# A change to a kernel

A Trainium2 kernel in Tile. Each change is traced through the code before it is run; then its result is given, and at the end why.

## The kernel

This version passes the check below. Parts that the changes do not touch are left out, as marked.

~~~python
import itertools
import math
from contextlib import ExitStack
import numpy as np
import concourse.bass as bass
import concourse.tile as tile
from concourse import mybir
from concourse._compat import with_exitstack
from concourse.masks import make_identity
F32 = mybir.dt.float32
AF = mybir.ActivationFunctionType
ALU = mybir.AluOpType
AX = mybir.AxisListType
PSUM = bass.MemoryType.PSUM
P = 128
D = 256
T = 1024
NT = T // P
# ... lines 19 to 21 left out
NH, HD, DR = 16, 16, 32
NPAIR = NH // 2
KD = HD + DR
VW = HD + 1
SCALE = 1.0 / math.sqrt(HD + DR)
QS = -SCALE
LOW, HIGH = 1e-30, 1e10
TURN = 1e17
DEPTH, HEADS, DH, WINDOW = 2, 8, 64, 128
INNER = HEADS * DH
HID = int(D * 4 * 2 / 3)
HCH = [(i, min(P, HID - i)) for i in range(0, HID, P)]
NHC = len(HCH)
CH = 512
NCH = T // CH
class Evacuate:
    def __init__(self, nc, pattern):
        self.nc, self.pattern, self.n = nc, pattern, 0
    def __call__(self, out, in_):
# ... lines 41 to 44 left out
        else:
            self.nc.scalar.copy(out, in_)
# ... lines 47 to 74 left out
):
    nc = tc.nc
    B = x.shape[0]
    const = ctx.enter_context(tc.tile_pool(name="const", bufs=1))
    dram = ctx.enter_context(tc.tile_pool(name="dram", bufs=1, space=bass.MemoryType.DRAM))
    ident = const.tile([P, P], F32, name="ident")
    make_identity(nc, ident)
    half = const.tile([P, 16], F32, name="half")
    nc.gpsimd.memset(half, -0.5)
    x2d = [dram.tile([P, NT, D], F32, tag=f"x2d{b}", name=f"x2d{b}") for b in range(B)]
# ... lines 85 to 88 left out
    def norm_some(xt, n, dst, off, wide, tag, small, psum, evac, b):
# ... lines 90 to 92 left out
            nc.vector.bn_stats(st, xt[:, t, :])
            nc.vector.bn_aggr(mv[:, t, :], st)
        ve = small.tile([P, n], F32, tag="ve", name=f"ve{b}")
        nc.vector.tensor_scalar(ve, mv[:, :, 1], EPS, None, ALU.add)
        rstd = small.tile([P, n], F32, tag="rstd", name=f"rstd{b}")
        rsqrt(rstd, ve, n)
        for g in range(n // 4):
            xn = wide.tile([P, 4, D], F32, tag=tag, name=f"xn{b}_{g}")
            for i in range(4):
                t = 4 * g + i
                nc.vector.tensor_scalar(
                    xn[:, i, :], xt[:, t, :], mv[:, t, 0:1], rstd[:, t : t + 1], ALU.subtract, ALU.mult
                )
            for c in range(2):
                ps = psum.tile([P, 512], F32, tag="mm", name=f"psn{b}_{g}_{c}")
                for i in range(4):
                    nc.tensor.transpose(ps[:, i * P : (i + 1) * P], xn[:, i, c * P : (c + 1) * P], ident)
                evac(dst[:, c, off + g * 512 : off + (g + 1) * 512], ps)
    def mla(ctx: ExitStack, verdict):
        wp = ctx.enter_context(tc.tile_pool(name="w_mla", bufs=1))
        p1 = ctx.enter_context(tc.tile_pool(name="p1", bufs=1))
        even = ctx.enter_context(tc.tile_pool(name="even", bufs=1))
        xp = ctx.enter_context(tc.tile_pool(name="x_mla", bufs=3))
        odd = ctx.enter_context(tc.tile_pool(name="odd", bufs=1))
        late = ctx.enter_context(tc.tile_pool(name="late", bufs=1))
        small = ctx.enter_context(tc.tile_pool(name="small1", bufs=2))
        pscore = ctx.enter_context(tc.tile_pool(name="pscore", bufs=2, space=PSUM))
        pacc = ctx.enter_context(tc.tile_pool(name="pacc", bufs=1, space=PSUM))
        psum = ctx.enter_context(tc.tile_pool(name="psum1", bufs=2, space=PSUM))
        of = (even, odd)
        on_v, on_a = Evacuate(nc, "v"), Evacuate(nc, "a")
        HALF = [slice(n * 512, (n + 1) * 512) for n in range(2)]
        def load_x(b):
            xt = xp.tile([P, NT, D], F32, tag="x", name=f"x{b}")
            for g in range(2):
                nc.sync.dma_start(
                    xt[:, 4 * g : 4 * g + 4, :],
# ... lines 130 to 135 stand in the diff
        wqrope = wp.tile([P, 2, DR], F32, name="wqrope")
        wkrope = wp.tile([P, DR], F32, name="wkrope")
        nc.scalar.dma_start(wqrope, W_q_rope.rearrange("(c p) d -> p c d", p=P))
        nc.scalar.dma_start(wkrope, W_k_rope)
        tab = wp.tile([P, 2, T], F32, name="tab")
        nc.scalar.dma_start(tab, rope_tab)
        wqnat = wp.tile([P, 2, D], F32, name="wqnat")
        nc.sync.dma_start(wqnat, W_q.rearrange("(c p) d -> p c d", p=P))
        wknat = wp.tile([P, D], F32, name="wknat")
        nc.sync.dma_start(wknat, W_k_up)
        wv = wp.tile([P, D], F32, name="wv")
        nc.sync.dma_start(wv, W_v_up)
        wout = late.tile([P, 2, D], F32, name="wout")
        nc.sync.dma_start(wout, W_o.rearrange("(c p) d -> p c d", p=P))
        wqr = wp.tile([P, 2, P], F32, name="wqr")
        wkr = wp.tile([P, 1, P], F32, name="wkr")
        HR = DR // 2
        for dst, src, plain in ((wqr, wqrope, (1, 1, 0, 0)), (wkr, wkrope.unsqueeze(1), (1, 0, 1, 0))):
            for n, same in enumerate(plain):
                for a in range(2):
# ... lines 156 to 172 stand in the diff
            nc.gpsimd.memset(t[:, :, : NH * VW].rearrange("p t (h d) -> p t h d", d=VW)[..., HD:], 1.0)
            nc.gpsimd.memset(t[:, :, NH * VW :], 1.0)
            vs.append(t)
        ers = [late.tile([P, 1280 + 2048 * c], F32, name=f"er{c}") for c in range(2)]
        most = wp.tile([P, B * 12], F32, name="most")
        least = wp.tile([P, B * 12], F32, name="least")
# ... lines 179 to 184 stand in the diff
                b = self.b
                if part == 0:
                    if n == 0:
                        self.found = []
                    self.mv = small.tile([P, 4, 2], F32, tag="mv", name=f"mv{b}_{n}")
                mv = self.mv
                st = small.tile([P, 2, 6], F32, tag="bnst", name=f"bnst{b}_{n}_{part}")
                for i in range(2):
                    nc.vector.bn_stats(st[:, i], self.x[:, 4 * n + 2 * part + i, :])
                for i in range(2):
                    nc.vector.bn_aggr(mv[:, 2 * part + i, :], st[:, i])
                if part == 0:
                    return
                ve = small.tile([P, 4], F32, tag="ve", name=f"ve{b}_{n}")
                nc.vector.tensor_scalar(ve, mv[:, :, 1], EPS, None, ALU.add)
                rstd = small.tile([P, 4], F32, tag="rstd", name=f"rstd{b}_{n}")
                rsqrt(rstd, ve, 4)
                self.found.append((mv, rstd))
            def normalise(self, n, part):
                mv, rstd = self.found[n]
                if part == 0:
                    if n == 0:
                        self.xn = []
                    self.xn.append(p1.tile([P, 4, D], F32, tag="xn", name=f"xn{self.b}_{n}", bufs=3))
                xn = self.xn[n]
                for i in (2 * part, 2 * part + 1):
                    nc.vector.tensor_scalar(
                        xn[:, i, :], self.x[:, 4 * n + i, :], mv[:, i, 0:1], rstd[:, i : i + 1],
                        ALU.subtract, ALU.mult,
                    )
            def turn(self, n):
                if n == 0:
                    self.xnT = p1.tile([P, 2, T], F32, tag="xnT", name=f"xnT{self.b}")
# ... lines 218 to 269 stand in the diff
                )
# ... lines 271 to 284 stand in the diff
                if q0 == kb * P:
                    nc.gpsimd.affine_select(
                        out=er[:, :P], in_=er[:, :P], pattern=[[1, P]],
                        compare_op=ALU.is_ge, fill=0.0, base=0, channel_multiplier=-1,
                    )
            def start(self):
                b = self.b
# ... lines 292 to 338 stand in the diff
                    self.onat[:, 4 * c : 4 * c + 4, 4 * g : 4 * g + 4, :], ps[:, :, :, :HD],
# ... lines 340 to 400 stand in the diff
        line, done = [], []
        with tc.manual_schedule(engines={E.PE, E.DVE, E.Activation, E.Pool}):
            for b in range(B + 1):
                for step in range(len(units) if b < B else 9):
# ... lines 405 to 425 stand in the diff
        nc.vector.tensor_scalar(ok[:, 1, :], least, 1 / TURN, None, ALU.is_ge)
        verdict.add(ok.rearrange("p m n -> p (m n)"), "turn")
    ST = CH // P
    NF = HID // P
    FULL = NF * P
    REST = HID - FULL
    def local(ctx: ExitStack, verdict):
        wa = ctx.enter_context(tc.tile_pool(name="w_att", bufs=1))
        small = ctx.enter_context(tc.tile_pool(name="small3", bufs=4))
        px = ctx.enter_context(tc.tile_pool(name="l_x", bufs=3))
        pxT = ctx.enter_context(tc.tile_pool(name="l_xT", bufs=2))
        p1 = ctx.enter_context(tc.tile_pool(name="l1", bufs=1))
        p2 = ctx.enter_context(tc.tile_pool(name="l2", bufs=2))
        ppair = [ctx.enter_context(tc.tile_pool(name="pair0", bufs=1, space=PSUM))]
        psum = ctx.enter_context(tc.tile_pool(name="psum3", bufs=3, space=PSUM))
        ppair.append(ctx.enter_context(tc.tile_pool(name="pair1", bufs=1, space=PSUM)))
        pacc = ctx.enter_context(tc.tile_pool(name="pacc3", bufs=1, space=PSUM))
        evac = Evacuate(nc, "a")
        ones = p1.tile([P, 32], F32, name="ones_l")
        nc.gpsimd.memset(ones, 1.0)
        rest_hid = p1.tile([P, CH], F32, name="rest_hid")
        nc.gpsimd.memset(rest_hid, 0.0)
        nc.gpsimd.memset(rest_hid[32:64], 1.0)
        stats = p1.tile([P, 2, B * DEPTH * NT], F32, name="stats")
        xs = [dram.tile([P, NT, D], F32, tag=f"xs{b}", name=f"xs{b}") for b in range(B)]
        ys = [dram.tile([T + 1, D], F32, tag=f"y{i}", name=f"y{i}") for i in range(3)]
        zero = p1.tile([1, P], F32, name="zero")
        nc.gpsimd.memset(zero, 0.0)
        for y in ys:
            nc.sync.dma_start(y[0:1, P:], zero)
        H = DH // 2
        def load_attention(l):
            w = {}
            w["qkv"] = wa.tile([P, 2, 3 * INNER], F32, tag="qkv", name=f"l_qkv{l}")
            nc.sync.dma_start(w["qkv"], wqkv[l].rearrange("(c p) e -> p c e", p=P))
            for name, src in (("cos", xpos_cos), ("sin", xpos_sin)):
                w[name] = wa.tile([P, NT, 2, DH], F32, tag=name, name=f"l_{name}{l}")
                nc.scalar.dma_start(w[name], src)
                f = wa.tile([P, 2, DH], F32, tag=f"f{name}", name=f"l_f{name}{l}")
                for i, sc_ in enumerate((q_scale, k_scale)):
# ... lines 466 to 470 left out
                nc.vector.tensor_tensor(
                    w[name], w[name], f.unsqueeze(1).to_broadcast([P, NT, 2, DH]), ALU.mult
                )
            return w
        def load_o(l):
            w = wa.tile([P, 4, D], F32, tag="o", name=f"l_o{l}")
# ... lines 477 to 484 left out
        def load_mlp(l):
# ... lines 486 to 488 left out
            w["2"] = wa.tile([P, NF + 1, D], F32, tag="2", name=f"l_2{l}")
# ... lines 490 to 508 left out
            with nc.allow_non_contiguous_dma(reason="columns of biases, once"):
# ... lines 510 to 521 left out
        def load_x2(b, n):
            xt = p1.tile([P, ST, D], F32, tag="x2", name=f"x2_{b}_{n}")
            nc.sync.dma_start(xt, x2d[b][:, ST * n : ST * n + ST])
            return xt
        def statistics(t, key):
# ... lines 527 to 532 left out
            nc.vector.tensor_scalar(ve, mv[:, :, 1], EPS, None, ALU.add)
# ... lines 534 to 536 left out
        def normalise(t, found):
            mv, rstd = found
            for i in range(ST):
                nc.vector.tensor_scalar(
                    t[:, i, :], t[:, i, :], mv[:, i, 0:1], rstd[:, i : i + 1], ALU.subtract, ALU.mult
                )
        def turn(dst, off, t, key, w=None):
            for c in range(2):
                ps = psum.tile([P, CH], F32, tag="mm", name=f"pst{key}_{c}")
                for i in range(ST):
                    nc.tensor.transpose(ps[:, i * P : (i + 1) * P], t[:, i, c * P : (c + 1) * P], ident)
                if w is None:
                    evac(dst[:, c, off : off + CH], ps)
                else:
                    nc.scalar.activation(
                        dst[:, c, off : off + CH], ps, AF.Identity, scale=w["gain"][:, c : c + 1],
                        bias=w["shift"][:, c : c + 1],
                    )
        def stream(b, l):
            xs_ = px.tile([P, NT, D], F32, tag="xs", name=f"xs{b}_{l}")
            parts = [slice(ST * n, ST * n + ST) for n in range(NCH)]
            for part in parts:
                nc.sync.dma_start(xs_[:, part], (xs if l else x2d)[b][:, part])
            yield
            if l == 0:
                found = [statistics(xs_[:, part], f"s{b}_{n}") for n, part in enumerate(parts)]
            yield
            if l == 0:
                for part, f in zip(parts, found):
                    normalise(xs_[:, part], f)
            yield
            xT = pxT.tile([P, 2, T + 1], F32, tag="xT", name=f"xT{b}_{l}")
            nc.gpsimd.memset(xT[:, 1, 0:1], 0.0)
            for n in range(NCH):
                turn(xT, 1 + n * CH, xs_[:, parts[n]], f"s{b}_{l}_{n}")
                yield xs_, xT
        qT = p1.tile([P, 4, T], F32, name="qT")
        pairs = [pool.tile([P, 4, 2 * P], F32, name=f"pair{i}") for i, pool in enumerate(ppair)]
# ... lines 575 to 577 left out
        class Pass:
            def __init__(self, n, l, b, w, x_, xT):
                self.n, self.l, self.b, self.w, self.x_, self.xT = n, l, b, w, x_, xT
                self.y = ys[n % 3]
                self.hs, self.rot, self.vs, self.kTs, self.pts, self.oTs = {}, {}, {}, {}, {}, {}
# ... lines 583 to 586 left out
            def qk(self, i):
# ... lines 588 to 599 left out
                nc.vector.tensor_tensor(t1, qk, A[:, i].unsqueeze(2).to_broadcast([P, 2, HEADS, DH]), ALU.mult)
                t2 = p1.tile([P, 2, HEADS, DH], F32, tag="t2", name=f"t2{key}")
                for lo, hi in ((0, H), (H, 0)):
                    nc.vector.tensor_tensor(
                        t2[:, :, :, lo : lo + H], qk[:, :, :, hi : hi + H],
                        S[:, i, :, lo : lo + H].unsqueeze(2).to_broadcast([P, 2, HEADS, H]), ALU.mult,
                    )
                ss = small.tile([P, 2, HEADS], F32, tag="ss", name=f"ss{key}")
                nc.vector.tensor_reduce(ss, sq, AX.X, ALU.add)
# ... lines 609 to 611 left out
                nc.gpsimd.tensor_tensor(t1, t1, t2, ALU.add)
                nc.gpsimd.tensor_tensor(t1, t1, rn.unsqueeze(3).to_broadcast([P, 2, HEADS, DH]), ALU.mult)
                self.rot[i] = t1
            def v(self, i):
                key = self.key(i)
                pv = psum.tile([P, INNER], F32, tag="mm", name=f"pv{key}")
# ... lines 618 to 623 left out
            def transposes(self, i):
                key = self.key(i)
                self.kTs[i] = p1.tile([P, 4, P], F32, tag="kT", name=f"kT{key}", bufs=2)
                r = self.rot.pop(i)
                for n, dst in ((0, qT[:, :, i * P : (i + 1) * P]), (1, self.kTs[i])):
                    ps = psum.tile([P, 4, P], F32, tag="mm", name=f"psq{key}_{n}")
                    flat = r[:, n].rearrange("p h d -> p (h d)")
                    for c in range(4):
                        nc.tensor.transpose(ps[:, c, :], flat[:, c * P : (c + 1) * P], ident)
                    evac(dst, ps)
            def scores(self, i):
                n = 2 if i + 1 < NT else 1
                kT = self.kTs.pop(i)
                self.pts[i] = []
                for g in range(2):
                    key = f"{self.key(i)}_{g}"
                    flat = next(turns)
                    for c in range(2):
                        for j in range(2):
                            rows = slice(64 * j, 64 * j + DH)
                            for t in range(4):
                                keys = slice(32 * t, 32 * t + 32)
                                q0, q1 = 32 * t, min(32 * t + 32 + P, n * P)
                                nc.tensor.matmul(
                                    flat[keys, 2 * j + c, q0:q1], kT[rows, 2 * g + c, keys],
                                    qT[rows, 2 * g + c, i * P + q0 : i * P + q1], start=True, stop=True,
                                )
                    pt = p1.tile([P, 4, 2 * P], F32, tag="pt", name=f"pt{key}", bufs=5)
                    nc.scalar.activation(pt[:, :, : n * P], flat[:, :, : n * P], AF.Exp, scale=-1.0)
                    nc.gpsimd.affine_select(
                        out=pt[:, :, :P], in_=pt[:, :, :P], pattern=[[0, 4], [1, P]],
                        compare_op=ALU.is_ge, fill=0.0, base=0, channel_multiplier=-1,
                    )
                    if n == 2:
                        nc.gpsimd.affine_select(
                            out=pt[:, :, P:], in_=pt[:, :, P:], pattern=[[0, 4], [-1, P]],
                            compare_op=ALU.is_ge, fill=0.0, base=0, channel_multiplier=1,
                        )
                    self.pts[i].append(pt)
            def values(self, i):
                key, vs, pts, oTs = self.key(i), self.vs, self.pts, self.oTs
                blocks = [(i - 1, P)] if i else []
                blocks.append((i, 0))
                o = pacc.tile([P, 2, 2, P], F32, tag="acc", name=f"o{key}")
                s = psum.tile([P, 2, P], F32, tag="mm", name=f"s{key}")
                for g in range(2):
                    for a in range(3):
                        for m, off in blocks:
                            for j in range(4):
                                h = 4 * g + j
                                rows = slice(32 * j, 32 * j + 32)
                                if a < 2:
                                    left = vs[m][:, h * DH + a * 32 : h * DH + a * 32 + 32]
                                nc.tensor.matmul(
                                    o[rows, g, a, :] if a < 2 else s[rows, g, :],
                                    left if a < 2 else ones,
                                    pts[m][g][:, 2 * (j % 2) + j // 2, off : off + P],
                                    start=(m == blocks[0][0]), stop=(m == i),
                                )
                rs = p2.tile([P, 2, P], F32, tag="lrs", name=f"rs{key}")
                nc.vector.reciprocal(rs, s)
                if i % 2 == 0:
                    oTs[i // 2] = p2.tile([P, 4, 2 * P], F32, tag="oT", name=f"oT{key}")
                at = self.n * NT + i
                nc.vector.tensor_reduce(stats[:, 1, at : at + 1], s, AX.XY, ALU.add)
                nc.vector.tensor_tensor(
                    oTs[i // 2][:, :, (i % 2) * P : (i % 2 + 1) * P].rearrange("p (g a) q -> p g a q", g=2),
                    o, rs.unsqueeze(2).to_broadcast([P, 2, 2, P]), ALU.mult,
                )
                nc.vector.tensor_reduce(stats[:, 0, at : at + 1], rs, AX.XY, ALU.add)
                if i:
                    del vs[i - 1], pts[i - 1]
            def output(self, n):
                oT = self.oTs.pop(n)
                x_, y, key = self.x_, self.y, f"{self.b}_{self.l}"
                two = slice(2 * n, 2 * n + 2)
                ps = psum.tile([P, 2, D], F32, tag="mm", name=f"psw{key}_{n}")
                for i in range(2):
                    for c in range(4):
                        nc.tensor.matmul(
                            ps[:, i, :], oT[:, c, i * P : (i + 1) * P], self.w["o"][:, c, :],
                            start=(c == 0), stop=(c == 3),
                        )
                nc.vector.tensor_tensor(x_[:, two], ps, x_[:, two], ALU.add)
                rows = slice(2 * n * P, (2 * n + 2) * P)
                nc.sync.dma_start(y[rows, :P].rearrange("(t p) d -> p t d", p=P), x_[:, two, :P])
                rows = slice(2 * n * P + 1, (2 * n + 2) * P + 1)
                nc.sync.dma_start(y[rows, P:].rearrange("(t p) d -> p t d", p=P), x_[:, two, P:])
                m, o = divmod(2 * n + 2, ST)
                if o == 0:
                    self.hs[m - 1] = p2.tile([P, ST, D], F32, tag="h", name=f"h{key}_{m - 1}")
                    rows = slice((m - 1) * CH, m * CH)
                    nc.sync.dma_start(self.hs[m - 1], y[rows].rearrange("(t p) d -> p t d", p=P))
# ... lines 717 to 733 left out
        def mlp():
# ... lines 735 to 741 left out
            for k, (q, n) in enumerate(chunks):
# ... lines 743 to 746 left out
                    ps = psum.tile([P, CH], F32, tag="mm", name=f"ag{key}_{i}")
# ... lines 748 to 773 left out
                for g in range(ST // 2):
                    two = slice(ST * n + 2 * g, ST * n + 2 * g + 2)
                    ps = psum.tile([P, 2, D], F32, tag="mm", name=f"psy{key}_{g}")
                    for t in range(2):
                        cols = slice((2 * g + t) * P, (2 * g + t + 1) * P)
# ... lines 779 to 782 left out
                    part = slice(ST * n + 2 * g, ST * n + 2 * g + 2)
                    if l + 1 < DEPTH:
                        nc.sync.dma_start(xs[b][:, part], x_[:, part])
                    else:
                        rows = slice(n * CH + 2 * g * P, n * CH + (2 * g + 2) * P)
# ... lines 788 to 808 left out
        for _ in range(3 + NCH):
# ... lines 810 to 812 left out
        units = mlp()
# ... lines 814 to 820 left out
        with tc.manual_schedule(engines={E.PE, E.DVE, E.Activation, E.Pool}):
            for step in range(windows + LAG):
# ... lines 823 to 830 left out
                late = step < windows and n and i == 0 and b == 0
# ... lines 832 to 860 left out
    def general_mla(ctx: ExitStack):
        wp = ctx.enter_context(tc.tile_pool(name="w_mla", bufs=1))
        xp = ctx.enter_context(tc.tile_pool(name="x_mla", bufs=2))
        p1 = ctx.enter_context(tc.tile_pool(name="p1", bufs=1))
        p2 = ctx.enter_context(tc.tile_pool(name="p2", bufs=2))
        small = ctx.enter_context(tc.tile_pool(name="small1", bufs=4))
        psum = ctx.enter_context(tc.tile_pool(name="psum1", bufs=3, space=PSUM))
# ... lines 868 to 877 left out
        wkvd = wp.tile([P, 2, P], F32, name="wkvd")
# ... lines 879 to 883 left out
        wq = wp.tile([P, 2, NPAIR, P], F32, name="wq")
        wk = wp.tile([P, NPAIR, P], F32, name="wk")
# ... lines 886 to 888 left out
        with nc.allow_non_contiguous_dma(reason="weights, once"):
            for c in range(2):
                rows = slice(c * P, (c + 1) * P)
# ... lines 892 to 914 left out
        wv = wp.tile([P, D], F32, name="wv")
        nc.sync.dma_start(wv, W_v_up)
        wout = wp.tile([P, 2, D], F32, name="wout")
        nc.sync.dma_start(wout, W_o.rearrange("(c p) d -> p c d", p=P))
        mask = wp.tile([P, T], F32, name="mask")
# ... lines 920 to 924 left out
        def rope(dst, wa, wb, rhs, scale, name):
            k = len(rhs)
            for n in range(2):
                cols = slice(n * 512, (n + 1) * 512)
                parts = []
                for w, tab, s in ((wa, cosT, "a"), (wb, sinT, "b")):
                    ps = psum.tile([P, 512], F32, tag="mm", name=f"ps{name}{s}{n}")
# ... lines 932 to 937 left out
        for b in range(B):
            xnT = p2.tile([P, 2, T], F32, tag="xnT", name=f"xnT{b}")
            norm_transposed(xt, xnT, 0, p2, "xn", small, psum, evac, f"a{b}")
            ckvT = p2.tile([P, T], F32, tag="ckvT", name=f"ckvT{b}")
            for n in range(2):
                cols = slice(n * 512, (n + 1) * 512)
                ps = psum.tile([P, 512], F32, tag="mm", name=f"psc{b}_{n}")
# ... lines 945 to 947 left out
            rq = p2.tile([P, T], F32, tag="rq", name=f"rq{b}")
            rope(rq, [wqa[:, 0, :], wqa[:, 1, :]], [wqb[:, 0, :], wqb[:, 1, :]],
                 [xnT[:, 0, :], xnT[:, 1, :]], QS, f"q{b}_")
            rk = p2.tile([P, T], F32, tag="rk", name=f"rk{b}")
# ... lines 952 to 954 left out
                ps = psum.tile([P, 512], F32, tag="mm", name=f"psv{b}_{g}")
# ... lines 956 to 963 left out
            for pr in range(NPAIR):
                qp = p2.tile([P, T], F32, tag="qp", name=f"qp{b}_{pr}")
                kp = p2.tile([P, T], F32, tag="kp", name=f"kp{b}_{pr}")
                for n in range(2):
                    cols = slice(n * 512, (n + 1) * 512)
                    ps = psum.tile([P, 512], F32, tag="mm", name=f"psk{b}_{pr}_{n}")
                    nc.tensor.matmul(ps, wk[:, pr, :], ckvT[:, cols], start=True, stop=True)
                    nc.vector.tensor_tensor(kp[:, cols], ps, rk[:, cols], ALU.add)
                    ps = psum.tile([P, 512], F32, tag="mm", name=f"psq{b}_{pr}_{n}")
# ... lines 973 to 977 left out
                acc = psum.tile([P, NT, 2, HD], F32, tag="acc", name=f"acc{b}_{pr}", bufs=1)
                sums = small.tile([P, NT, 2], F32, tag="sums", name=f"sums{b}_{pr}")
                for qt in range(NT):
                    nk = (qt + 1) * P
                    scs = []
                    for j in range(2):
                        rows = slice(64 * j, 64 * j + KD)
                        sc = psum.tile([P, T], F32, tag="big", name=f"sc{b}_{pr}_{qt}_{j}", bufs=2)
# ... lines 986 to 991 left out
                    for j, sc in enumerate(scs):
                        h = 2 * pr + j
                        key = f"{b}_{h}_{qt}"
                        pt = p2.tile([P, T], F32, tag="p", name=f"p{key}", bufs=3)
# ... lines 996 to 1006 left out
                            ps = psum.tile([P, 512], F32, tag="mm", name=f"pst{key}_{g0}")
# ... lines 1008 to 1025 left out
            for t in range(NT):
                ps = psum.tile([P, 512], F32, tag="mm", name=f"pso{b}_{t}")
                for c in range(2):
                    nc.tensor.transpose(ps[:, c * P : (c + 1) * P], onat[:, t, c * P : (c + 1) * P], ident)
                oT = p2.tile([P, 2, P], F32, tag="oT", name=f"oT{b}_{t}")
                evac(oT.rearrange("p c t -> p (c t)"), ps[:, :D])
                ps = psum.tile([P, 512], F32, tag="mm", name=f"psx{b}_{t}")
# ... lines 1033 to 1086 left out
    def general_local(ctx: ExitStack):
        p1 = ctx.enter_context(tc.tile_pool(name="f1", bufs=1))
        p2 = ctx.enter_context(tc.tile_pool(name="f2", bufs=2))
        p3 = ctx.enter_context(tc.tile_pool(name="f3", bufs=3))
        small = ctx.enter_context(tc.tile_pool(name="small2", bufs=4))
        psum = ctx.enter_context(tc.tile_pool(name="psum2", bufs=3, space=PSUM))
        evac = Evacuate(nc, "va")
        mask = p1.tile([P, 2, WINDOW], F32, name="mask2")
# ... lines 1095 to 1115 left out
        def window(l, b, w, xT, before):
# ... lines 1117 to 1126 left out
            pv = psum.tile([P, INNER], F32, tag="mm", name=f"pv{key}")
# ... lines 1128 to 1154 left out
            for i, pool in ((0, p2), (1, p3)):
                ps = psum.tile([P, 4, P], F32, tag="mm", name=f"psq{key}_{i}")
                flat = rot[:, i].rearrange("p h d -> p (h d)")
# ... lines 1158 to 1166 left out
            acc = psum.tile([P, HEADS, DH], F32, tag="acc", name=f"acc{key}", bufs=1)
            sums = small.tile([P, HEADS], F32, tag="wsums", name=f"sums{key}")
            for g in range(2):
                sc = psum.tile([P, 4, 2, WINDOW], F32, tag="big", name=f"sc{key}_{g}", bufs=2)
# ... lines 1171 to 1189 left out
                    ps = psum.tile([P, 4, P], F32, tag="mm", name=f"pst{key}_{g}_{i0}")
# ... lines 1191 to 1210 left out
                oT = p1.tile([P, 4, CH], F32, tag="oT", name=f"oT{b}_{l}_{n}")
                for i in range(CH // P):
                    kv, o = window(l, b, n * (CH // P) + i, xT, kv)
                    ps = psum.tile([P, 4, P], F32, tag="mm", name=f"pso{b}_{l}_{n}_{i}")
# ... lines 1215 to 1219 left out
                    ps = psum.tile([P, CH], F32, tag="mm", name=f"psw{b}_{l}_{n}_{m}")
# ... lines 1221 to 1233 left out
                mu = psum.tile([P, CH], F32, tag="mm", name=f"mu{key}")
# ... lines 1235 to 1241 left out
                var = psum.tile([P, 4], F32, tag="mm", name=f"var{key}")
# ... lines 1243 to 1255 left out
                rb = psum.tile([P, CH], F32, tag="mm", name=f"rb{key}")
# ... lines 1257 to 1278 left out
                    ps = psum.tile([P, CH], F32, tag="mm", name=f"psy{key}_{o}")
# ... lines 1280 to 1296 left out
                ps = psum.tile([P, 2, D], F32, tag="mm", name=f"psf{b}_{g}")
# ... lines 1298 to 1337 left out
    with tc.tile_pool(name="psum_v", bufs=1, space=PSUM) as psum:
        ps = psum.tile([1, 1], F32, name="psbad")
        nc.tensor.matmul(ps, bad, column, start=True, stop=True)
        nc.vector.tensor_copy(count, ps)
    taken = nc.values_load(count[0:1, 0:1], min_val=0, max_val=P)
    with tc.If(taken > 0):
        with ExitStack() as one:
            general_mla(one)
        with ExitStack() as weights:
# ... lines 1347 to 1349 left out
            with tc.tile_pool(name="rawtables", bufs=1) as tmp:
# ... lines 1351 to 1368 left out
    scale = base[None, :] ** ((t.astype(np.float64) - T // 2) / (WINDOW // 2))[:, None]
# ... lines 1370 to 1373 left out
    for tab in (c2, s2):
# ... lines 1375 to 1384 left out
def _build(inputs):
    import concourse.bacc as bacc
    nc = bacc.Bacc("TRN2", target_bir_lowering=False, num_devices=1)
    arrays, args = {}, []
    for name, a in [(n, inputs[n]) for n in _INS] + list(_tables().items()):
        a = np.ascontiguousarray(a)
        arrays[f"in_{name}_dram"] = a
        args.append(
            nc.dram_tensor(f"in_{name}_dram", a.shape, mybir.dt.from_np(a.dtype), kind="ExternalInput").ap()
# ... lines 1394 to 1404 left out
~~~

## The check

Each version is built for the chip and then run in the instruction-level simulator with its race detector on. The run must end, and the outputs must be finite and agree with the reference within bounds. A version can fail by a data race, a semaphore race, a deadlock, NaN or inf, wrong values, a read of memory that it has not written, or a refusal by the build. The simulator fills memory that was never written with NaN and refuses most reads of bytes that still belong to an earlier tile. Tile gives a tile its slot at its first write; tiles of one tag take their slots in the order in which the code first writes them, while other ready work may be reordered; a deadlock over slots is found when the kernel is built. The race detector takes semaphore waits and drains, with what follows from them, as order. Queue order serves between TensorE's matmuls and transposes, except in the row-tile case below; on another engine it does not order a compute instruction's write after an earlier compute instruction's read, whatever the distance. It also counts as data races, when nothing orders them, two engines on one PSUM bank and 32-partition quadrant, reads included; two matmuls from different row tiles of one tiling mode into one bank and quadrant; and two Pool instructions in which different Q7 cores both read or both write the same 16 partitions, the cores being counted from each operand's start partition. A wait on an engine's compute instruction covers its earlier compute instructions. Most reads of SBUF or PSUM bytes last written under another tensor's name are refused, padding included.

## Change 1, to the kernel above

~~~diff
--- before.py
+++ after.py
@@ -130,6 +130,10 @@
                     x[b, g * 512 : (g + 1) * 512].rearrange("(t p) d -> p t d", p=P),
                 )
             return xt
+        def times(out, w, rhs, start, stop):
+            nc.tensor.matmul(out, w, rhs, start=start, stop=stop)
+        def flip(out, t):
+            nc.tensor.transpose(out, t, ident)
         first = load_x(0)
         wkvd = wp.tile([P, 2, P], F32, name="wkvd")
         nc.scalar.dma_start(wkvd, W_kv_down.rearrange("(c p) d -> p c d", p=P))
@@ -156,17 +160,21 @@
                     lo = (a if same else 1 - a) * HR
                     nc.scalar.copy(dst[:, :, n * DR + a * HR : n * DR + a * HR + HR], src[:, :, lo : lo + HR])
         wq = wp.tile([P, 2, 2, 4, 2, HD], F32, name="wq")
-        wk = wp.tile([P, 2, 2, 4, 2, HD], F32, name="wk")
-        nc.gpsimd.memset(wk, 0.0)
+        wk = wp.tile([P, 2, 4, 2, HD], F32, name="wk")
+        mask = wp.tile([P, 2], F32, name="mask")
+        for e in range(2):
+            nc.vector.tensor_reduce(
+                mask[:, e : e + 1], ident.rearrange("p (r e d) -> p r e d", e=2, d=HD)[:, :, e, :], AX.XY, ALU.add
+            )
         for m in range(2):
             for e in range(2):
                 cols = slice(128 * m + 64 * e, 128 * m + 64 * e + 64)
                 nc.scalar.copy(
                     wq[:, :, m, :, e, :], wqnat[:, :, cols].rearrange("p c (r d) -> p c r d", d=HD)
                 )
-                nc.scalar.copy(wk[:, m, e, :, e, :], wknat[:, cols].rearrange("p (r d) -> p r d", d=HD))
+                nc.scalar.copy(wk[:, m, :, e, :], wknat[:, cols].rearrange("p (r d) -> p r d", d=HD))
         wq = wq.rearrange("p c m r e d -> p c m (r e d)")
-        wk = wk.rearrange("p m e r f d -> p (m e) (r f d)")
+        wk = wk.rearrange("p m r e d -> p m (r e d)")
         vs = []
         for i in range(2):
             t = of[i].tile([P, NT, NH * VW + 32 - VW], F32, name=f"v{i}")
@@ -179,6 +187,7 @@
         class Batch:
             def __init__(self, b):
                 self.b = b
+                self.sums = {}
             def load(self):
                 self.x = load_x(self.b) if self.b else first
             def statistics(self, n, part):
@@ -218,52 +227,56 @@
                 for c in range(2):
                     ps = psum.tile([P, 512], F32, tag="mm", name=f"psn{self.b}_{n}_{c}")
                     for i in range(4):
-                        nc.tensor.transpose(
-                            ps[:, i * P : (i + 1) * P], self.xn[n][:, i, c * P : (c + 1) * P], ident
-                        )
+                        flip(ps[:, i * P : (i + 1) * P], self.xn[n][:, i, c * P : (c + 1) * P])
                     on_a(self.xnT[:, c, HALF[n]], ps)
-            def dense(self, name, ws, rhs, n):
-                ps = psum.tile([P, 512], F32, tag="mm", name=f"{name}{self.b}_{n}")
-                for c, w in enumerate(ws):
-                    nc.tensor.matmul(ps, w, rhs[c][:, HALF[n]], start=(c == 0), stop=(c == len(ws) - 1))
-                return ps
-            def down(self, n):
-                if n == 0:
+            def dense(self, name, ws, rhs, n, c):
+                if c == 0:
+                    self.sums[name, n] = psum.tile([P, 512], F32, tag="mm", name=f"{name}{self.b}_{n}")
+                ps = self.sums[name, n]
+                times(ps, ws[c], rhs[c][:, HALF[n]], c == 0, c == len(ws) - 1)
+                return self.sums.pop((name, n)) if c == len(ws) - 1 else None
+            def down(self, n, c):
+                if n == c == 0:
                     self.xnc = [self.xnT[:, 0, :], self.xnT[:, 1, :]]
                     self.ckvT = p1.tile([P, T], F32, tag="ckvT", name=f"ckvT{self.b}")
-                on_a(self.ckvT[:, HALF[n]], self.dense("psc", [wkvd[:, 0, :], wkvd[:, 1, :]], self.xnc, n))
-            def rope_q(self, n):
-                if n == 0:
+                ps = self.dense("psc", [wkvd[:, 0, :], wkvd[:, 1, :]], self.xnc, n, c)
+                if ps is not None:
+                    on_a(self.ckvT[:, HALF[n]], ps)
+            def rope_q(self, n, c):
+                if n == c == 0:
                     self.rq = p1.tile([P, T], F32, tag="rq", name=f"rq{self.b}")
-                ps = self.dense("psrq", [wqr[:, 0, :], wqr[:, 1, :]], self.xnc, n)
-                nc.vector.tensor_tensor(self.rq[:, HALF[n]], ps, tab[:, 0, HALF[n]], ALU.mult)
+                ps = self.dense("psrq", [wqr[:, 0, :], wqr[:, 1, :]], self.xnc, n, c)
+                if ps is not None:
+                    nc.vector.tensor_tensor(self.rq[:, HALF[n]], ps, tab[:, 0, HALF[n]], ALU.mult)
             def rope_k(self, n):
                 if n == 0:
                     self.rk = p1.tile([P, T], F32, tag="rk", name=f"rk{self.b}")
-                ps = self.dense("psrk", [wkr[:, 0, :]], [self.ckvT], n)
+                ps = self.dense("psrk", [wkr[:, 0, :]], [self.ckvT], n, 0)
                 nc.vector.tensor_tensor(self.rk[:, HALF[n]], ps, tab[:, 1, HALF[n]], ALU.mult)
-            def query(self, m, n):
-                if m == n == 0:
+            def query(self, m, n, c):
+                if m == 0 and n == 1 and c == 0:
                     self.q = of[self.b % 2].tile([P, 2, T], F32, tag="q", name=f"q{self.b}")
-                on_a(
-                    self.q[:, m, HALF[n]],
-                    self.dense(f"psq{m}_", [wq[:, 0, m, :], wq[:, 1, m, :]], self.xnc, n),
-                )
-            def keys(self, g):
-                if g == 0:
-                    self.k = []
-                k = of[self.b % 2].tile([P, T], F32, tag=f"k{g}", name=f"k{self.b}_{g}")
-                for n in range(2):
-                    on_a(k[:, HALF[n]], self.dense(f"psk{g}_", [wk[:, g, :]], [self.ckvT], n))
-                self.k.append(k)
+                ps = self.dense(f"psq{m}_", [wq[:, 0, m, :], wq[:, 1, m, :]], self.xnc, n, c)
+                if ps is not None:
+                    on_a(self.q[:, m, HALF[n]], ps)
+            def keys(self, m, n):
+                if n == 0:
+                    if m == 0:
+                        self.k = []
+                    for e in range(2):
+                        g = 2 * m + e
+                        self.k.append(of[self.b % 2].tile([P, T], F32, tag=f"k{g}", name=f"k{self.b}_{g}"))
+                ps = self.dense(f"psk{m}_", [wk[:, m, :]], [self.ckvT], n, 0)
+                for e in range(2):
+                    nc.scalar.activation(
+                        self.k[2 * m + e][:, HALF[n]], ps, AF.Identity, scale=mask[:, e : e + 1]
+                    )
             def value(self, g):
                 self.v = vs[self.b % 2]
                 ps = psum.tile([P, 512], F32, tag="mm", name=f"psv{self.b}_{g}")
                 for i in range(2):
                     t = 2 * g + i
-                    nc.tensor.matmul(
-                        ps[:, i * D : (i + 1) * D], self.ckvT[:, t * P : (t + 1) * P], wv, start=True, stop=True
-                    )
+                    times(ps[:, i * D : (i + 1) * D], self.ckvT[:, t * P : (t + 1) * P], wv, True, True)
                 on_v(
                     self.v[:, 2 * g : 2 * g + 2, : NH * VW].rearrange("p a (h d) -> p a h d", h=NH)[..., :HD],
                     ps.rearrange("p (a h d) -> p a h d", a=2, h=NH),
@@ -271,14 +284,16 @@
             def block(self, c, kb):
                 q0 = max(c * 512, kb * P)
                 w = (c + 1) * 512 - q0
-                at = sum(min(512, (c + 1) * 512 - i * P) for i in range(kb))
+                at = 0
+                for i in list(range(4 * c + 1)) + [4 * c + 1, 4 * c + 3, 4 * c + 2]:
+                    if i == kb:
+                        break
+                    at += (c + 1) * 512 - max(c * 512, i * P)
                 return q0, w, ers[c][:, at : at + w]
             def rotary(self, c, kb):
                 q0, w, er = self.block(c, kb)
                 ps = psum.tile([P, 512], F32, tag="mm", name=f"psR{self.b}_{c}_{kb}")
-                nc.tensor.matmul(
-                    ps[:, :w], self.rk[:, kb * P : (kb + 1) * P], self.rq[:, q0 : q0 + w], start=True, stop=True
-                )
+                times(ps[:, :w], self.rk[:, kb * P : (kb + 1) * P], self.rq[:, q0 : q0 + w], True, True)
                 n = 12 * self.b + 8 * (1 - c) + kb
                 nc.scalar.activation(er, ps[:, :w], AF.Exp, scale=SCALE, accum_out=most[:, n : n + 1])
                 nc.vector.tensor_reduce(least[:, n : n + 1], er, AX.X, ALU.min)
@@ -292,47 +307,57 @@
                 self.onat = late.tile([P, NT, NH, HD], F32, tag="onat", name=f"onat{b}")
                 self.rs = small.tile([P, NT, NH], F32, tag="rs", name=f"rs{b}")
                 self.acc = {}
-            def scores(self, c, g, kb):
-                q0, w, _ = self.block(c, kb)
-                pts = []
-                for i in range(2):
-                    key = f"{self.b}_{c}_{g}_{kb}_{i}"
-                    sc = pscore.tile([P, 2, 512], F32, tag="sc", name=f"sc{key}")
-                    for j in range(2):
-                        rows = slice(64 * i + 32 * j, 64 * i + 32 * j + 32)
+            def scores(self, key, parts):
+                two = [pscore.tile([P, 2, 512], F32, tag="sc", name=f"sc{self.b}_{key}_{i}") for i in range(2)]
+                lo = 0
+                for c, g, kb in parts:
+                    q0, w, _ = self.block(c, kb)
+                    for n in range(4):
+                        rows = slice(32 * n, 32 * n + 32)
                         nc.tensor.matmul(
-                            sc[:, j, :w], self.k[g][rows, kb * P : (kb + 1) * P],
+                            two[n // 2][:, n % 2, lo : lo + w], self.k[g][rows, kb * P : (kb + 1) * P],
                             self.q[rows, g // 2, q0 : q0 + w], start=True, stop=True,
                         )
-                    pts.append((sc, late.tile([P, 2, 512], F32, tag="pt", name=f"pt{key}", bufs=6)))
-                for sc, pt in pts:
-                    nc.scalar.activation(pt[:, :, :w], sc[:, :, :w], AF.Exp, scale=SCALE)
-                return [pt for _, pt in pts]
-            def turned(self, c, g, kb, pts):
+                    lo += w
+                pts = []
+                for i, sc in enumerate(two):
+                    pt = late.tile([P, 2, 512], F32, tag="pt", name=f"pt{self.b}_{key}_{i}", bufs=6)
+                    nc.scalar.activation(pt, sc, AF.Exp, scale=SCALE)
+                    pts.append(pt)
+                return pts
+            def turned(self, parts, pts):
+                c, g, kb = parts[0]
                 _, w, er = self.block(c, kb)
+                if len(parts) == 2 and parts[1][1] == g:
+                    er = ers[c][:, sum(512 for i in range(4 * c + 1)) :][:, :512]
+                    w = 512
                 er = er.unsqueeze(1)
                 for pt in pts:
-                    nc.vector.tensor_tensor(pt[:, :, :w], pt[:, :, :w], er.to_broadcast([P, 2, w]), ALU.mult)
-            def values(self, c, g, kb, pts):
-                q0, w, _ = self.block(c, kb)
-                if kb == 0:
-                    self.acc[g] = pacc.tile([P, 512], F32, tag=f"acc{g % 2}", name=f"acc{self.b}_{c}_{g}")
-                for n in range(4):
-                    h = 4 * g + n
-                    nc.tensor.matmul(
-                        self.acc[g][32 * n : 32 * n + 32, q0 - c * 512 :], self.v[:, kb, h * VW : h * VW + 32],
-                        pts[n // 2][:, n % 2, :w], start=(kb == 0), stop=(kb == 4 * c + 3),
-                    )
-                if kb == 4 * c + 3:
-                    oT = late.tile([P, 512], F32, tag="oaT", name=f"oaT{self.b}_{c}_{g}", bufs=2)
-                    on_a(oT, self.acc.pop(g))
-                    return oT
+                    t = pt.rearrange("p j (s w) -> p (j s) w", w=w)
+                    nc.vector.tensor_tensor(t, t, er.to_broadcast([P, 1024 // w, w]), ALU.mult)
+            def values(self, parts, pts):
+                lo, ended = 0, []
+                for c, g, kb in parts:
+                    q0, w, _ = self.block(c, kb)
+                    if kb == 0:
+                        self.acc[g] = pacc.tile([P, 512], F32, tag=f"acc{g % 2}", name=f"acc{self.b}_{c}_{g}")
+                    for n in range(4):
+                        h = 4 * g + n
+                        nc.tensor.matmul(
+                            self.acc[g][32 * n : 32 * n + 32, q0 - c * 512 :],
+                            self.v[:, kb, h * VW : h * VW + 32], pts[n // 2][:, n % 2, lo : lo + w],
+                            start=(kb == 0), stop=(kb == 4 * c + 3),
+                        )
+                    lo += w
+                    if kb == 4 * c + 3:
+                        oT = late.tile([P, 512], F32, tag="oaT", name=f"oaT{self.b}_{c}_{g}", bufs=2)
+                        on_a(oT, self.acc.pop(g))
+                        ended.append((c, g, oT))
+                return ended
             def finished(self, c, g, oT):
                 ps = psum.tile([P, 4, 4, 32], F32, tag="mm", name=f"pst{self.b}_{c}_{g}")
                 for i in range(4):
-                    nc.tensor.transpose(
-                        ps[:, i].rearrange("p h d -> p (h d)"), oT[:, i * P : (i + 1) * P], ident
-                    )
+                    flip(ps[:, i].rearrange("p h d -> p (h d)"), oT[:, i * P : (i + 1) * P])
                 r = self.rs[:, 4 * c : 4 * c + 4, 4 * g : 4 * g + 4]
                 nc.vector.reciprocal(r, ps[:, :, :, HD])
                 nc.vector.tensor_tensor(
@@ -340,61 +365,81 @@
                     r.unsqueeze(3).to_broadcast([P, 4, 4, HD]), ALU.mult,
                 )
             def out_turn(self, t):
-                if t == 0:
-                    self.oTs = {}
+                if t == 4:
+                    self.oTs, self.adds = {}, {}
+                elif t == 0:
                     verdict(self.rs.rearrange("p t h -> p (t h)"), f"a{self.b}")
                 ps = psum.tile([P, 4, P], F32, tag="mm", name=f"pso{self.b}_{t}")
                 for i in range(4):
                     flat = self.onat[:, t + i // 2].rearrange("p h d -> p (h d)")
-                    nc.tensor.transpose(ps[:, i, :], flat[:, (i % 2) * P : (i % 2 + 1) * P], ident)
+                    flip(ps[:, i, :], flat[:, (i % 2) * P : (i % 2 + 1) * P])
                 self.oTs[t] = late.tile([P, 4, P], F32, tag="oT", name=f"oT{self.b}_{t}", bufs=2)
                 on_a(self.oTs[t], ps)
-            def out_add(self, t):
-                oT = self.oTs.pop(t)
-                ps = psum.tile([P, 2, D], F32, tag="mm", name=f"psx{self.b}_{t}")
-                for i in range(2):
-                    for c in range(2):
-                        nc.tensor.matmul(
-                            ps[:, i], oT[:, 2 * i + c, :], wout[:, c, :], start=(c == 0), stop=(c == 1)
-                        )
-                two = slice(t, t + 2)
-                nc.vector.tensor_tensor(self.x[:, two, :], ps, self.x[:, two, :], ALU.add)
-                nc.sync.dma_start(x2d[self.b][:, two], self.x[:, two, :])
+            def out_add(self, t, i):
+                if i == 0:
+                    self.adds[t] = psum.tile([P, 2, D], F32, tag="mm", name=f"psx{self.b}_{t}")
+                ps = self.adds[t]
+                for c in range(2):
+                    times(ps[:, i], self.oTs[t][:, 2 * i + c, :], wout[:, c, :], c == 0, c == 1)
+                if i == 1:
+                    del self.oTs[t], self.adds[t]
+                    two = slice(t, t + 2)
+                    nc.vector.tensor_tensor(self.x[:, two, :], ps, self.x[:, two, :], ALU.add)
+                    nc.sync.dma_start(x2d[self.b][:, two], self.x[:, two, :])
         beside = {}
         def at(step, who, name, *args):
             beside.setdefault(step, []).append((who, name, args))
-        for i in range(4):
-            at(i, 0, "rotary", 0, i)
-            at(4 + i, -1, "out_turn", 2 * i)
-            at(5 + i, -1, "out_add", 2 * i)
-        at(0, 1, "load")
-        for n in range(2):
-            for part in range(2):
-                at(9 + 2 * n + part, 1, "statistics", n, part)
-                at(12 + 2 * n + part, 1, "normalise", n, part)
-            at(16 + 2 * n, 1, "turn", n)
-            at(17 + 2 * n, 1, "down", n)
-            at(20 + n, 1, "rope_q", n)
-            for m in range(2):
-                at(22 + 2 * m + n, 1, "query", m, n)
-            at(30 + n, 1, "rope_k", n)
-        for i in range(4):
-            at(26 + i, 1, "keys", i)
-            at(40 + i, 1, "value", i)
-        for i in range(8):
-            at(32 + i, 1, "rotary", 1, i)
+        for step, who, *what in (
+            (0, 1, "load"), (0, 0, "query", 1, 1, 0), (0, 0, "query", 1, 1, 1),
+            (1, 0, "value", 2),
+            (2, 0, "keys", 1, 0),
+            (3, 0, "keys", 1, 1), (3, 1, "statistics", 0, 0),
+            (4, -1, "out_turn", 0), (4, 0, "query", 0, 0, 0), (4, 1, "statistics", 0, 1),
+            (5, -1, "out_add", 0, 0), (5, -1, "out_turn", 2), (5, 1, "statistics", 1, 0),
+            (6, -1, "out_add", 0, 1), (6, 0, "query", 0, 0, 1),
+            (7, -1, "out_add", 2, 0), (7, 1, "statistics", 1, 1),
+            (8, -1, "out_add", 2, 1), (8, 0, "value", 3),
+            (9, 0, "query", 1, 0, 0), (9, 1, "normalise", 0, 0),
+            (10, 0, "query", 1, 0, 1), (10, 0, "rotary", 0, 3), (10, 1, "normalise", 0, 1),
+            (11, 0, "rotary", 0, 0),
+            (12, 0, "rotary", 0, 2), (12, 1, "turn", 0), (12, 1, "normalise", 1, 0),
+            (13, 1, "down", 0, 0), (13, 1, "normalise", 1, 1),
+            (14, 1, "down", 0, 1),
+            (15, 0, "rotary", 0, 1),
+            (16, 1, "turn", 1),
+            (17, 1, "down", 1, 0),
+            (18, 1, "down", 1, 1), (18, 1, "rope_q", 0, 0),
+            (19, 1, "rope_q", 0, 1),
+            (20, 1, "rope_q", 1, 0), (20, 1, "rope_k", 0),
+            (21, 1, "rope_q", 1, 1),
+            (22, 1, "rope_k", 1), (22, 1, "query", 0, 1, 0),
+            (23, 1, "query", 0, 1, 1),
+            (24, 1, "keys", 0, 0), (24, 1, "value", 0),
+            (25, 1, "value", 1),
+            (26, 1, "keys", 0, 1),
+            (27, 1, "rotary", 1, 0),
+            (28, 1, "rotary", 1, 1),
+            (29, 1, "rotary", 1, 2), (29, 1, "rotary", 1, 7),
+            (30, 0, "out_turn", 4), (30, 1, "rotary", 1, 3),
+            (31, 0, "out_add", 4, 0), (31, 1, "rotary", 1, 6),
+            (32, 0, "out_add", 4, 1), (32, 0, "out_turn", 6),
+            (33, 1, "rotary", 1, 4),
+            (34, 0, "out_add", 6, 0), (34, 1, "rotary", 1, 5),
+            (35, 0, "out_add", 6, 1),
+        ):
+            at(step, who, *what)
         batches = [Batch(b) for b in range(B)]
         def do(b, step, only=(-1, 0, 1)):
             for who, name, args in beside.get(step, []):
                 if who in only and 0 <= b + who < B:
                     getattr(batches[b + who], name)(*args)
-        units = [
-            (c, 2 * pair + i, kb)
-            for c in (1, 0)
-            for pair in range(2)
-            for kb in range(4 * c + 4)
-            for i in range(2)
-        ]
+        units = []
+        for c in (1, 0):
+            for g in (0, 2):
+                k0 = 4 * c
+                units += [[(c, i, kb)] for kb in range(k0 + 1) for i in (g, g + 1)]
+                units.append([(c, g, k0 + 2), (c, g + 1, k0 + 2)])
+                units += [[(c, i, k0 + 1), (c, i, k0 + 3)] for i in (g, g + 1)]
         for step in range(len(units)):
             do(-1, step)
         E = mybir.EngineType
@@ -405,21 +450,18 @@
                     if b < B:
                         if step == 0:
                             batches[b].start()
-                        line.append((batches[b], units[step], batches[b].scores(*units[step])))
+                        line.append((batches[b], units[step], batches[b].scores(step, units[step])))
                     if len(line) > 1 or b == B:
                         for bt, unit, pts in line[-2 : -1] if b < B else line[-1:] if step == 0 else []:
-                            bt.turned(*unit, pts)
-                    if len(line) > 2 or b == B:
-                        if line:
-                            bt, unit, pts = line.pop(0)
-                            oT = bt.values(*unit, pts)
-                        else:
-                            oT = None
-                        if done:
-                            bt0, args = done.pop(0)
-                            bt0.finished(*args)
-                        if oT is not None:
-                            done.append((bt, (unit[0], unit[1], oT)))
+                            bt.turned(unit, pts)
+                    ended = []
+                    if len(line) > 2 or b == B and line:
+                        bt, unit, pts = line.pop(0)
+                        ended = [(bt, e) for e in bt.values(unit, pts)]
+                    if done:
+                        bt, e = done.pop(0)
+                        bt.finished(*e)
+                    done += ended
                     do(b, step)
         ok = small.tile([P, 2, B * 12], F32, tag="okr", name="okr", bufs=1)
         nc.vector.tensor_scalar(ok[:, 0, :], most, TURN, None, ALU.is_le)
~~~

### Trace

1. The hunks in order.
 - `times` and `flip` wrap `matmul` and `transpose`. They touch no new buffers.
 - `wk` shrinks to [P,2,4,2,HD], its memset is removed, and `mask` [P,2] is reduced from `ident` on VectorE.
 - `Batch.sums` is a new dictionary of open PSUM tiles.
 - `dense`, `down`, `rope_q` and `query` take a contraction index `c`, so one tile of tag "mm" can stay open over several calls.
 - `keys(m, n)` writes two `k` tiles from one PSUM tile, scaled by `mask`.
 - `block` reorders `ers` regions. `scores`, `turned` and `values` take lists of parts that share one 512-column tile.
 - `out_add(t, i)` is split in two and holds its "mm" tile in `self.adds`.
 - The `at` table is rewritten, `units` becomes a list of lists, and the loop's `done` handling changes.

2. `mask`: `ident` viewed as (r e d) with e=2, d=16 gives [P,4,16] for each e. The sum over both free axes is 1 where (p//16)%2 equals e, else 0. The output columns 0 and 1 cover [P,2]. In `keys`, partition 32r+16e+d of `ps` holds head 8m+4e+r, which is 4g+r for g=2m+e. Multiplying by `mask[:, e]` zeroes the other parity, as the zero columns of the old `wk` did. Does any byte of the smaller `wk` stay unwritten without the memset? The four copies `wk[:, m, :, e, :]` cover all m and e, so none does. A [P,1] scale on an ACTIVATE is a legal pointer operand.

3. `block`: for c=1 the order is kb 0..4 (2560 columns), 5 (384), 7 (128), 6 (256), in total 3328 = 1280+2048. For c=0 it is 512+384+128+256 = 1280. A unit `[(c,i,k0+1),(c,i,k0+3)]` takes 384+128 = 512 columns from `sum(512 ...)`, which is 2560 or 512, exactly those two regions. The unit of two kb=k0+2 parts has w=256 and views `pt` as four runs of 256, each multiplied by the same `er`. The indices agree.

4. `scores`: each unit writes two tiles of two banks, and heads n=0..3 use rows 32n. Could two row tiles meet in one bank? The output `two[n // 2][:, n % 2, lo : lo + w]` gives row tile n its own bank, and the second part sends the same row tile to the same bank. Every unit fills 512 columns: one 512 part, 384+128, or 256+256. The whole-tile `Exp` therefore reads only written columns. `start=True` clears only bits, and nothing in those banks accumulates.

5. `values`: the kb order within one g is 0..k0, k0+2, k0+1, k0+3. It starts at kb=0 and stops at 4c+3, which is the last one. Units per c: c=1 has 2×(10+1+2)=26 and c=0 has 2×(2+1+2)=10, so 36 steps, 0..35. The last c=1 units are 24 and 25. Their values come at steps 26 and 27 and their `finished` at 27 and 28, before `out_turn 4` at step 30. Rotary for the next batch's `ers[1]` begins at step 27, after `turned` of unit 25 at step 26. These orders close.

6. Slots of tag "mm": `psum1` has `bufs=2`. PSUM is full: `pscore` 2×2 banks, `acc0` and `acc1` 2, "mm" 2, making 8. Every tile of `dense`, `value`, `rotary`, `finished`, `out_turn` and `out_add` uses one of these two slots. An open split group holds a slot until its last matmul and the evacuation after it. The question is whether three are ever needed at once.

7. Most windows: `down 0` opens at step 13 and closes at 14. `rope_q 1` opens at 20, `rope_k 0` passes through the other slot, and 21 closes it. `query 1 0` opens at 9. At step 10 `finished` may use the other slot, then `query 1 0 1` closes the group before `rotary 0 3`. `out_add 4` opens at 31 and `rotary 1 6` uses the other slot. It closes at 32 before `out_turn 6`. One open group plus one transient tile fits two slots.

8. Steps 4 to 6 with 1 <= b < B, in code order on TensorE:
 - Step 4: `(4, -1, "out_turn", 0)` takes a slot, and `on_a` frees it. `(4, 0, "query", 0, 0, 0)` then allocates `psq0_{b}_0` with c=0. `dense` returns None and stores the tile in `self.sums`. One slot is held.
 - Step 5: `(5, -1, "out_add", 0, 0)` allocates `psx{b-1}_0`. Only i=0 is written and nothing reads it yet. The second slot is held.
 - Step 5, next entry: `(5, -1, "out_turn", 2)` allocates `pso{b-1}_2` and its first `flip` writes it. This is a third live tile on two slots.
 - Step 6: `(6, -1, "out_add", 0, 1)` and `(6, 0, "query", 0, 0, 1)` would finish the two open tiles.

9. Can either held slot be freed before `out_turn 2` writes? The `psq0_` tile is freed after `on_a(self.q[:, m, HALF[n]], ps)`, which runs only for c=1, at step 6. The `psx` tile is freed after the `tensor_tensor` under `if i == 1`, also step 6, and that instruction reads the whole tile. Both need TensorE matmuls that the code places after the transposes of `out_turn 2`.

10. Could TensorE be reordered so that step 6 goes first? The loop stands inside `with tc.manual_schedule(engines={E.PE, E.DVE, E.Activation, E.Pool})`, which names the TensorE queue as ordered by hand, so the code order holds there. The Trainium skill's page "TensorE: Matmul & The Clock Gate" states that only LDWEIGHTS are pulled ahead and MATMULs stay in program order. The transposes wait for a slot, and the matmuls that free it stand behind them. That is a cycle over slots.

11. Does the window occur? It needs batch b-1 >= 0 and b < B together, so B >= 2. `B = x.shape[0]` is not printed as a number. The even and odd pools, `x_mla` with `bufs=3` and the neighbouring batches -1, 0, 1 are built for several batches. With B=1 entries of `who` -1 run only at b=B, where `who` 0 is excluded, and the cycle would be absent. At b=0 there is no `out_add` of an earlier batch, so the first meeting is at b=1.

12. Remaining place: `xnT` of batch b is last read by `query 1 0 1` at step 10, and `turn 0` of b+1 rewrites it at step 12. `ckvT` is last read by `value 3` at step 8, before `down 0 0` at 13. `rq` and `rk` are last read by `rotary 0 1` at 15, before `rope_q` at 18. These close.

13. Weighing: the operands, regions and coverage hold. The one fault is three live "mm" tiles on two slots at step 5 from the second batch on, with both holders finished only by later TensorE work. It does not depend on timing, and such a cycle is found while the kernel is built, ahead of any simulated value. The forecast is a deadlock over PSUM slots. What remains in doubt is the unprinted batch count and how strictly the manual schedule keeps order.

Verdict before the run: it deadlocks (chance of passing: 7 in 100).

### Result

The version deadlocked.

~~~text
DeadlockException: Deadlock detected!
Tile x3_2306 (needed by I-2307, InstDMACopy from kernel.py::128) is waiting for a slot of tag 'x' of pool 'x_mla' (bufs=3); all of that tag's slots are held by x0_107, x1_330, x2_1290.
Tile pso0_2_1444 (needed by I-1445, InstMatmult from kernel.py::136) is waiting for a slot of tag 'mm' of pool 'psum1' (bufs=2); all of that tag's slots are held by psq0_1_0_1414, psx0_0_1441.
If the tiles on a line above must be live at the same time, raise bufs= for their tag or give some of them another tag.
  line 1444, in kernel: nc, arrays = _build(inputs)
  line 1439, in _build: with tile.TileContext(nc) as tc:
~~~

## Trying a fix

Step 8 found it: tag 'mm' of `psum1` (`bufs=2`) is held by psq0_1_0_1414 and psx0_0_1441 while pso0_2_1444 waits. The x3_2306 line follows, since x0_107 still awaits the unfinished `out_add`. The split query must open after `(6, -1, "out_add", 0, 1)` closes.

~~~diff
--- before.py
+++ after.py
@@ -395,8 +395,8 @@
             (2, 0, "keys", 1, 0),
             (3, 0, "keys", 1, 1), (3, 1, "statistics", 0, 0),
-            (4, -1, "out_turn", 0), (4, 0, "query", 0, 0, 0), (4, 1, "statistics", 0, 1),
+            (4, -1, "out_turn", 0), (4, 1, "statistics", 0, 1),
             (5, -1, "out_add", 0, 0), (5, -1, "out_turn", 2), (5, 1, "statistics", 1, 0),
-            (6, -1, "out_add", 0, 1), (6, 0, "query", 0, 0, 1),
-            (7, -1, "out_add", 2, 0), (7, 1, "statistics", 1, 1),
+            (6, -1, "out_add", 0, 1), (6, 0, "query", 0, 0, 0),
+            (7, 0, "query", 0, 0, 1), (7, -1, "out_add", 2, 0), (7, 1, "statistics", 1, 1),
             (8, -1, "out_add", 2, 1), (8, 0, "value", 3),
             (9, 0, "query", 1, 0, 0), (9, 1, "normalise", 0, 0),
~~~

At step 5 only `psx` is open beside the transient `pso`. The query opens at step 6 after that sum closes, and closes at step 7 before `out_add 2 0` opens. Its half of `q` is first needed at step 26, and `xnT` is rewritten only at step 12. Every other window holds one open group and one transient tile. A race or space fault hidden by the early stop remains possible, but a pass is likely. Chance of passing: 84 in 100.

The patched version passed the check.

The run confirms that the patched version, not run on a chip, builds and passes the check. The patch cures the fault. It gives up the query beside step 4: its two halves stand at steps 6 and 7. "The split query must open after" is too strong: opening `psx0_0` only at step 6, after `out_turn 2`, would also have left `out_turn 2` a slot. “Every other window holds one open group and one transient tile” gives only the most at one time: the query at steps 9 and 10 has no transient tile beside it.

## Why change 1 failed

The rule comes from the message: a third tile of a two-slot tag waits until a holder is released. Before the change, `dense` and `out_add` each opened a tile and issued all its matmuls in one call, and the read that frees it followed before the next entry. No sum of tag `mm` stayed open across entries. Splitting both removed that protection where their windows met.

On a chip. The build stops while the instructions are being ordered, so no program exists and nothing reaches a chip.

The trace in hindsight. The forecast was right. Step 8 decided it by listing the live `mm` tiles in code order; step 9 showed that both holders end only at step 6.

Step 7 is false in "At step 10 `finished` may use the other slot": `ended` fills at steps 0, 1, 13, 14, 26, 27, 31 and 32, so `finished` runs at 1, 2, 14, 15, 27, 28, 32 and 33. The places where it does meet an open group are step 14, beside `down 0`, and step 32, beside `out_add 4`; two slots suffice there, and the patched version builds with both.

Step 10 guessed from the name `manual_schedule`, and its cited page describes the engine's queue, which does not decide a build-time cycle; the message supports the fixed order. Step 11's doubt about the batch count is settled: a tile for `x3` means at least four batches.

To carry over. When the work on a tile is split over several steps of a hand-ordered schedule, as with these accumulation groups, list for each step which tiles of its tag stay open, and check that a slot is free for each new tile that the order places before the instructions that release the open ones.
